# A change to a kernel

A Trainium2 kernel in Tile for eight cores. Each change is traced through the code before it is run; then its result is given, and at the end why.

## The inputs

From the reference program:

~~~python
kernel_name = 'mk_flamingo_gated_d1_seqx_r8_fe298c'
~~~

The reference program's inputs, by name, type and shape, before any split over the cores:

~~~text
x: bfloat16 [32, 56, 256]
ctx_2048: bfloat16 [32, 1500, 256]
g_xattn: bfloat16 [1]
g_ffn: bfloat16 [1]
L0_xattn_Wq: bfloat16 [256, 256]
L0_xattn_Wk: bfloat16 [256, 256]
L0_xattn_Wv: bfloat16 [256, 256]
L0_ffn_W_gate: bfloat16 [16, 256]
L0_ffn_W_qkv: bfloat16 [768, 256]
~~~

## The kernel

This version passes the check below.

~~~python
import concourse.bass as bass
import concourse.tile as tile
from concourse import mybir
BF = mybir.dt.bfloat16
F32 = mybir.dt.float32
U32 = mybir.dt.uint32
ACTF = mybir.ActivationFunctionType
ALU = mybir.AluOpType
AX = mybir.AxisListType
ENG = mybir.EngineType
NB = 4
NT = 56
D = 256
CT = 125
NCH = 12
NC = NB * NCH
GROUPS = [(0, 2), (2, 2), (4, 4), (8, 4)] + [(12 + 4 * i, 4) for i in range(9)]
NG = len(GROUPS)
LOC = {}
for _g, (_a, _n) in enumerate(GROUPS):
    for _k in range(_n):
        LOC[_a + _k] = (_g, _k)
SC8 = 8 ** -0.5
GS = 18
def input_shard_spec():
    ax = ("core_a", "core_b", "hbm")
    return {"x": (ax, None, None), "ctx_2048": (ax, None, None)}
def kernel(tc, ins, outs):
    with tc.manual_schedule(engines={ENG.PE, ENG.Activation, ENG.DVE, ENG.Pool}):
        body(tc, ins, outs)
def body(tc, ins, outs):
    nc = tc.nc
    x, ctx = ins["x"], ins["ctx_2048"]
    out = outs[0]
    Wq, Wk, Wv = ins["L0_xattn_Wq"], ins["L0_xattn_Wk"], ins["L0_xattn_Wv"]
    Wg, Wqkv = ins["L0_ffn_W_gate"], ins["L0_ffn_W_qkv"]
    with (
        tc.sbuf_pool(name="const", bufs=1) as cp,
        tc.sbuf_pool(name="work", bufs=2) as wp,
        tc.psum_pool(name="ps_s", bufs=3) as psS,
        tc.psum_pool(name="ps_x", bufs=1) as psX,
        tc.psum_pool(name="ps_y", bufs=1) as psY,
    ):
        nc.scalar.preload_act_table_set("natural_log_exp_and_others")
        ident = cp.tile([128, 128], BF, name="ident")
        nc.gpsimd.memset(ident[:], 1.0)
        nc.gpsimd.affine_select(out=ident[:], in_=ident[:], pattern=[[-1, 128]], compare_op=ALU.is_equal,
                                fill=0.0, base=0, channel_multiplier=1)
        ctx_sb = [cp.tile([CT, NCH, D], BF, name=f"ctx{b}") for b in range(NB)]
        xx = cp.tile([128, 2, D], BF, name="xx")
        xt = [xx[:, p] for p in range(2)]
        wcat = cp.tile([128, 2, 2, D], BF, name="wcat")
        wq_n = cp.tile([128, 2, D], BF, name="wq_n")
        wqkv_n = cp.tile([128, 6, D], BF, name="wqkv_n")
        wg_n = cp.tile([16, D], BF, name="wg_n")
        gx = cp.tile([128, 2], BF, name="gx")
        nc.vector.memset(xx[:], 0.0)
        warm = cp.tile([128, 512], BF, name="warm")
        nc.vector.memset(warm[:], 0.0)
        ctx_v = [ctx[b].rearrange("(p j) d -> p j d", j=NCH) for b in range(NB)]
        x_v = x[:].rearrange("(p b) n d -> b n p d", b=2)
        nc.sync.dma_start(out=ctx_sb[0][:, 0:2, :], in_=ctx_v[0][:, 0:2, :])
        nc.scalar.dma_start(out=xx[0:NT], in_=x_v[0])
        nc.scalar.dma_start(out=xx[64:64 + NT], in_=x_v[1])
        nc.sync.dma_start(out=wcat[:, 0], in_=Wk[:].rearrange("(i two) c -> i two c", two=2))
        nc.sync.dma_start(out=wcat[:, 1], in_=Wv[:].rearrange("(i two) c -> i two c", two=2))
        nc.scalar.dma_start(out=wq_n[:], in_=Wq[:].rearrange("(h i) c -> i h c", i=128))
        nc.sync.dma_start(out=ctx_sb[0][:, 2:4, :], in_=ctx_v[0][:, 2:4, :])
        nc.sync.dma_start(out=ctx_sb[0][:, 4:8, :], in_=ctx_v[0][:, 4:8, :])
        nc.sync.dma_start(out=ctx_sb[0][:, 8:, :], in_=ctx_v[0][:, 8:, :])
        nc.sync.dma_start(out=gx[:, 0:1], in_=ins["g_xattn"][:].unsqueeze(0).to_broadcast([128, 1]))
        nc.sync.dma_start(out=gx[:, 1:2], in_=ins["g_ffn"][:].unsqueeze(0).to_broadcast([128, 1]))
        for b in range(1, NB):
            nc.sync.dma_start(out=ctx_sb[b][:], in_=ctx_v[b])
        nc.sync.dma_start(out=wqkv_n[:], in_=Wqkv[:].rearrange("(h i) c -> i h c", i=128))
        nc.sync.dma_start(out=wg_n[:], in_=Wg[:])
        eps6 = cp.tile([128, 1], F32, name="eps6")
        nc.vector.memset(eps6[:], 1e-6)
        eps5 = cp.tile([128, 1], F32, name="eps5")
        nc.vector.memset(eps5[:], 1e-5)
        bm4 = cp.tile([128, 2, 2], BF, name="bm4")
        bm16 = cp.tile([128, 8], BF, name="bm16")
        with nc.allow_low_precision(reason="exact 0/1 masks"):
            nc.vector.tensor_reduce(bm4[:], ident[:].rearrange("p (j g d i) -> p g i j d", j=4, g=2, i=2), AX.XY, ALU.add)
            nc.vector.tensor_reduce(bm16[:], ident[:].rearrange("p (a d) -> p a d", a=8), AX.X, ALU.add)
        kT = [cp.tile([128, 2, n, 128], BF, name=f"kT{g}") for g, (_, n) in enumerate(GROUPS)]
        kv = [cp.tile([CT, n, 32, GS], BF, name=f"kv{g}") for g, (_, n) in enumerate(GROUPS)]
        for g in range(NG):
            nc.vector.memset(kv[g][:, :, 16:32, 16:17], 1.0)
        NP = 5
        P = [cp.tile([128, 32, 64], BF, name=f"P{i}") for i in range(NP)]
        for t in P:
            nc.gpsimd.memset(t[:, :, NT:64], 0.0)
        for g in range(NG):
            nc.gpsimd.memset(kT[g][:, :, :, CT:128], 0.0)
        qbd = [cp.tile([128, 2, 4, NT], BF, name=f"qbd{b}") for b in range(NB)]
        att = [cp.tile([128, 32, 8], F32, name=f"att{p}") for p in range(2)]
        for p in range(2):
            nc.gpsimd.memset(att[p][:], 0.0)
        acc = [cp.tile([128, 16, 17], F32, name=f"acc{b}") for b in range(NB)]
        def X(shape, dt, nm):
            return psX.tile(shape, dt, name=nm, tag="x")
        def Y(shape, dt, nm):
            return psY.tile(shape, dt, name=nm, tag="y")
        wps = Y([128, 512], F32, "warm")
        for _ in range(6):
            nc.tensor.matmul(wps[:], ident[:], warm[:], start=True, stop=True)
        wkvT = cp.tile([128, 4, 2, 128], BF, name="wkvT")
        wqT = cp.tile([128, 2, 2, 128], BF, name="wqT")
        def prep(srcs, dst, permute, alloc, eng):
            ps = alloc([128, 2, 2, 128], BF, "wt")
            for h in range(2):
                for c in range(2):
                    nc.tensor.transpose(ps[:, h, c], srcs[h][:, 128 * c:128 * c + 128], ident[:])
            if permute:
                eng(dst.rearrange("p h c (g d i) -> p (h c g) d i", d=8, i=2),
                    ps[:].rearrange("p h c (g i d) -> p (h c g) d i", i=2, d=8))
            else:
                eng(dst, ps[:])
        def rsqrt_(dst, src, scale, epst, n, tag):
            t = wp.tile([128, n], F32, name="rs" + tag)
            p = src.shape[0]
            nc.scalar.activation(t[0:p], src, ACTF.Ln, bias=epst[0:p], scale=scale)
            nc.scalar.activation(dst, t[0:p], ACTF.Exp, scale=-0.5)
        def qpath(p, alloc, evac):
            st = wp.tile([128, 6], F32, name="stq")
            mv = wp.tile([128, 2], F32, name="mvq")
            nc.vector.bn_stats(st[:], xt[p])
            nc.vector.bn_aggr(mv[:], st[:])
            yield
            rstd = wp.tile([128, 1], F32, name="rstdq")
            rsqrt_(rstd[:], mv[:, 1:2], 1.0, eps5, 1, "lnq")
            if p == 1:
                yield
            h = wp.tile([128, D], BF, name="hq")
            nc.vector.tensor_scalar(h[:], xt[p], mv[:, 0:1], rstd[:], ALU.subtract, ALU.mult)
            yield
            ps = alloc([128, 2, 128], BF, "hT")
            for c in range(2):
                nc.tensor.transpose(ps[:, c, :], h[:, 128 * c:128 * c + 128], ident[:])
            hT = wp.tile([128, 2, 128], BF, name="hTq")
            evac(hT[:], ps[:])
            yield
            ps = alloc([128, 2, 8, 8, 2], F32, "qps")
            for c in range(2):
                nc.tensor.matmul(ps[:], hT[:, c, :], wqT[:, :, c], start=(c == 0), stop=(c == 1))
            q = wp.tile([128, 16, 8, 2], F32, name="q_f", bufs=1)
            sq = wp.tile([128, 16, 8, 2], F32, name="q_sq", bufs=1)
            pq = ps[:].rearrange("p h g d i -> p (h g) d i")
            if p == 0:
                nc.scalar.activation(sq[:], pq, ACTF.Square)
                nc.vector.tensor_copy(q[:], pq)
            else:
                nc.vector.tensor_copy(q[:], pq)
                nc.gpsimd.tensor_tensor(sq[:], q[:], q[:], ALU.mult)
                yield
            ss = wp.tile([128, 16, 2], F32, name="q_ss")
            nc.vector.tensor_reduce(ss[:], sq[:].rearrange("p g d i -> p g i d"), AX.X, ALU.add)
            yield
            r = wp.tile([128, 16, 2], F32, name="q_r")
            rsqrt_(r[:].rearrange("p g i -> p (g i)"), ss[:].rearrange("p g i -> p (g i)"), 0.125, eps6, 32, "q")
            yield
            qh = wp.tile([128, 16, 8, 2], BF, name="q_h")
            (nc.vector if p == 0 else nc.gpsimd).tensor_tensor(
                qh[:], q[:], r[:].unsqueeze(2).to_broadcast([128, 16, 8, 2]), ALU.mult)
            yield
            pt = alloc([128, 2, 128], BF, "qT")
            qf = qh[:].rearrange("p g d i -> p (g d i)")
            for c in range(2):
                nc.tensor.transpose(pt[:, c, :], qf[:, 128 * c:128 * c + 128], ident[:])
            qT = wp.tile([128, 2, 128], BF, name="qT_sb")
            evac(qT[:], pt[:])
            for b2 in range(2):
                b = 2 * p + b2
                for c in range(2):
                    eng = nc.vector if (b, c) == (0, 0) else nc.gpsimd
                    eng.tensor_tensor(
                        qbd[b][:, c], qT[:, c, 64 * b2:64 * b2 + NT].unsqueeze(1).to_broadcast([128, 4, NT]),
                        bm4[:].rearrange("p g i -> p (g i)").unsqueeze(2).to_broadcast([128, 4, NT]), ALU.mult)
                if b == 0:
                    yield
            yield
        cTs, rss, kns = {}, {}, {}
        def st_T(G, alloc=None, evac=None):
            c0, n = GROUPS[G]
            b, k0 = c0 // NCH, c0 % NCH
            ps = (alloc or Y)([128, 2, n, 128], BF, "cT")
            for k in range(n):
                for c in range(2):
                    nc.tensor.transpose(ps[:, c, k, 0:CT], ctx_sb[b][:, k0 + k, 128 * c:128 * c + 128],
                                        ident[0:CT, 0:CT])
            cTs[G] = wp.tile([128, 2, n, CT], BF, name="cT_sb", bufs=3)
            (evac or nc.vector.tensor_copy)(cTs[G][:], ps[:, :, :, 0:CT])
            rss[G] = wp.tile([CT, n, 16, 2], F32, name="kss", bufs=3)
        def st_KV(u, alloc=None, mode="pool"):
            G, k = LOC[u]
            cT = cTs[G]
            ps = (alloc or X)([128, 32, 16], F32, "kvp")
            for c in range(2):
                nc.tensor.matmul(ps[0:CT], cT[:, c, k], wkvT[:, :, c], start=(c == 0), stop=(c == 1))
            kk = kv[G][:, k, 0:16, 0:16]
            sq = wp.tile([CT, 16, 8, 2], F32, name="ksq", bufs=2)
            if mode == "act":
                nc.scalar.activation(sq[:].rearrange("p g d i -> p g (d i)"), ps[0:CT, 0:16], ACTF.Square)
                nc.vector.tensor_copy(kk, ps[0:CT, 0:16])
                nc.vector.tensor_reduce(rss[G][:, k], sq[:].rearrange("p g d i -> p g i d"), AX.X, ALU.add)
                return lambda: nc.scalar.copy(kv[G][:, k, 16:32, 0:16], ps[0:CT, 16:32])
            if mode == "evac":
                nc.scalar.copy(kv[G][:, k, :, 0:16], ps[0:CT])
            else:
                nc.vector.tensor_copy(kv[G][:, k, :, 0:16], ps[0:CT])
            nc.gpsimd.tensor_tensor(sq[:].rearrange("p g d i -> p g (d i)"), kk, kk, ALU.mult)
            if mode == "last":
                return lambda: nc.vector.tensor_reduce(rss[G][:, k], sq[:].rearrange("p g d i -> p g i d"),
                                                       AX.X, ALU.add)
            t1 = wp.tile([CT, 16, 4, 2], F32, name="kt1", bufs=2)
            nc.gpsimd.tensor_tensor(t1[:], sq[:, :, 0:4], sq[:, :, 4:8], ALU.add)
            t2 = wp.tile([CT, 16, 2, 2], F32, name="kt2", bufs=2)
            nc.gpsimd.tensor_tensor(t2[:], t1[:, :, 0:2], t1[:, :, 2:4], ALU.add)
            nc.gpsimd.tensor_tensor(rss[G][:, k], t2[:, :, 0], t2[:, :, 1], ALU.add)
        rts = {}
        lns = {}
        def st_LN(G):
            n = GROUPS[G][1]
            lns[G] = wp.tile([CT, n * 32], F32, name="rsk")
            nc.scalar.activation(lns[G][:], rss[G][:].rearrange("p k g i -> p (k g i)"), ACTF.Ln, bias=eps6[0:CT],
                                 scale=0.125)
        def st_EX(G):
            rts[G] = wp.tile([CT, GROUPS[G][1], 16, 2], BF, name="kr_r", bufs=3)
            nc.scalar.activation(rts[G][:].rearrange("p k g i -> p (k g i)"), lns[G][:], ACTF.Exp, scale=-0.5)
        def st_LE(G):
            st_LN(G)
            st_EX(G)
        def st_mul(G):
            n = GROUPS[G][1]
            kn = wp.tile([CT, n, 16, 8, 2], BF, name="kn", bufs=2)
            kns[G] = kn
            for k in range(n):
                nc.vector.tensor_tensor(
                    kn[:, k], kv[G][:, k, 0:16, 0:16].rearrange("p g (d i) -> p g d i", i=2),
                    rts[G][:, k].unsqueeze(2).to_broadcast([CT, 16, 8, 2]), ALU.mult)
        def st_kT(G, alloc=None, evac=None):
            c0, n = GROUPS[G]
            ps = (alloc or Y)([128, 2, n, 128], BF, "kTp")
            for k in range(n):
                kf = kns[G][:, k].rearrange("p g d i -> p (g d i)")
                for h in range(2):
                    nc.tensor.transpose(ps[:, h, k, 0:CT], kf[:, 128 * h:128 * h + 128], ident[0:CT, 0:CT])
            (evac or nc.vector.tensor_copy)(kT[G][:, :, :, 0:CT], ps[:, :, :, 0:CT])
        pairs = {}
        def st_S(c):
            b = c // NCH
            pr = [psS.tile([128, 2, 512], F32, name="s", tag="s") for _ in range(2)]
            pairs[c] = pr
            for h in range(2):
                for j in range(4):
                    sl = slice(32 * j, 32 * j + 32)
                    nc.tensor.matmul(pr[j // 2][:, j % 2, 224 * h:224 * h + 224], kT[LOC[c][0]][sl, h, LOC[c][1]],
                                     qbd[b][sl, h].rearrange("p a n -> p (a n)"), start=(h == 0), stop=True,
                                     skip_group_check=True)
        def st_E(c, t):
            Pt = P[c % NP]
            nc.scalar.activation(
                Pt[:, 16 * t:16 * t + 16, 0:NT].rearrange("p (j s) n -> p j s n", j=2),
                pairs[c][t][:, :, 0:448].rearrange("p j (s n) -> p j s n", n=NT), ACTF.Exp, scale=SC8)
        def st_PV(c, n=2):
            b = c // NCH
            ps = Y([128, 16, 17], F32, "pv")
            first = True
            for cc in range(c, c + n):
                Pt = P[cc % NP]
                for j in range(4):
                    for h in range(2):
                        for g2 in range(2):
                            sidx = (j * 2 + h) * 2 + g2
                            gp = 8 * h + 2 * j + g2
                            nc.tensor.matmul(ps[:, gp], Pt[0:CT, 2 * sidx:2 * sidx + 2].rearrange("p a n -> p (a n)"),
                                             kv[LOC[cc][0]][:, LOC[cc][1], 16 + gp, 0:17], start=first,
                                             stop=(cc == c + n - 1),
                                             skip_group_check=True)
                            first = False
            if c % NCH == 0:
                nc.vector.tensor_copy(acc[b][:], ps[:])
            else:
                nc.vector.tensor_tensor(acc[b][:], ps[:], acc[b][:], ALU.add)
        def finish(b):
            p, b2 = b // 2, b % 2
            rec = wp.tile([128, 16], F32, name="rec")
            nc.vector.reciprocal(rec[:], acc[b][:, :, 16])
            av = att[p][:].rearrange("p (g two) d -> p g two d", two=2)
            for o in range(2):
                nc.vector.tensor_tensor(
                    av[64 * b2:64 * b2 + NT, :, o, :], acc[b][64 * o:64 * o + NT, :, 8 * o:8 * o + 8],
                    rec[64 * o:64 * o + NT].unsqueeze(2).to_broadcast([NT, 16, 8]), ALU.mult)
        tg = cp.tile([128, 2], F32, name="tg")
        cmask = cp.tile([128, 8, NT], BF, name="cmask")
        iota16 = cp.tile([128, 16], F32, name="iota16")
        ebuf = cp.tile([128, 16, 64], BF, name="ebuf")
        vbd = [cp.tile([128, 2, 17], BF, name=f"vbd{b2}") for b2 in range(2)]
        w2T = cp.tile([128, 2, 6, 128], BF, name="w2T")
        wgT = cp.tile([128, 2, 16], BF, name="wgT")
        def gates():
            gs = cp.tile([128, 2], F32, name="gs")
            nc.gpsimd.tensor_scalar(gs[:], gx[:], 0.0, 2.0, ALU.is_ge, ALU.mult)
            nc.gpsimd.tensor_scalar(gs[:], gs[:], -1.0, None, ALU.add)
            ga = cp.tile([128, 2], F32, name="ga")
            nc.gpsimd.tensor_tensor(ga[:], gx[:], gs[:], ALU.mult)
            yield
            ge = cp.tile([128, 2], F32, name="ge")
            nc.scalar.activation(ge[:], ga[:], ACTF.Exp, scale=-2.0)
            gl = cp.tile([128, 2], F32, name="gl")
            nc.scalar.activation(gl[:], ge[:], ACTF.Ln, bias=1.0)
            gd = cp.tile([128, 2], F32, name="gd")
            nc.scalar.activation(gd[:], gl[:], ACTF.Exp, scale=-1.0)
            yield
            gn = cp.tile([128, 2], F32, name="gn")
            nc.gpsimd.tensor_scalar(gn[:], ge[:], -1.0, 1.0, ALU.mult, ALU.add)
            nc.gpsimd.tensor_tensor(gn[:], gn[:], gs[:], ALU.mult)
            nc.gpsimd.tensor_tensor(tg[:], gn[:], gd[:], ALU.mult)
            yield
        def ffn_memsets():
            nc.gpsimd.memset(cmask[:], 0.0)
            for b2 in range(2):
                sl = slice(64 * b2, 64 * b2 + 64)
                nc.gpsimd.affine_select(out=cmask[sl], in_=cmask[sl], pattern=[[0, 8], [-1, NT]],
                                        compare_op=ALU.is_ge, fill=-1e30, base=0, channel_multiplier=1)
            nc.gpsimd.iota(iota16[:], pattern=[[1, 16]], base=0, channel_multiplier=0,
                           allow_small_or_imprecise_dtypes=True)
            nc.gpsimd.memset(ebuf[:], 0.0)
            for b2 in range(2):
                nc.gpsimd.memset(vbd[b2][:], 0.0)
                for o in range(2):
                    nc.gpsimd.memset(vbd[b2][64 * o:64 * o + 64, o, 16:17], 1.0)
        def prep_ffn(k0):
            ps = X([128, 2, 3, 128], BF, "wt")
            for ch in range(2):
                for k in range(3):
                    nc.tensor.transpose(ps[:, ch, k], wqkv_n[:, k0 + k, 128 * ch:128 * ch + 128], ident[:])
            nc.vector.tensor_copy(w2T[:, :, k0:k0 + 3], ps[:])
            if k0 == 0:
                ps = Y([128, 2, 16], BF, "wt")
                for ch in range(2):
                    nc.tensor.transpose(ps[:, ch], wg_n[:, 128 * ch:128 * ch + 128], ident[0:16, 0:16])
                nc.vector.tensor_copy(wgT[:], ps[:])
        def ffn(p, res):
            x1 = wp.tile([128, D], F32, name="x1")
            nc.vector.scalar_tensor_tensor(x1[:], att[p][:].rearrange("p h d -> p (h d)"), tg[:, 0:1], xt[p],
                                           ALU.mult, ALU.add)
            st = wp.tile([128, 6], F32, name="stf")
            mv = wp.tile([128, 2], F32, name="mvf")
            nc.vector.bn_stats(st[:], x1[:])
            nc.vector.bn_aggr(mv[:], st[:])
            yield
            rstd = wp.tile([128, 1], F32, name="rstdf")
            rsqrt_(rstd[:], mv[:, 1:2], 1.0, eps5, 1, "lnf")
            yield
            hb = wp.tile([128, D], BF, name="hf")
            nc.vector.tensor_scalar(hb[:], x1[:], mv[:, 0:1], rstd[:], ALU.subtract, ALU.mult)
            yield
            ps = X([128, 2, 128], BF, "hT")
            for c in range(2):
                nc.tensor.transpose(ps[:, c, :], hb[:, 128 * c:128 * c + 128], ident[:])
            hT = wp.tile([128, 2, 128], BF, name="hTf")
            nc.vector.tensor_copy(hT[:], ps[:])
            yield
            pg = Y([128, 2, 256], F32, "pg")
            for c in range(2):
                nc.tensor.matmul(pg[:, 1, 0:16], hT[:, c], wgT[:, c], start=(c == 0), stop=(c == 1))
            for h in range(2):
                for c in range(2):
                    nc.tensor.matmul(pg[:, 0, 128 * h:128 * h + 128], w2T[:, c, h], hT[:, c],
                                     start=(c == 0), stop=(c == 1))
            pkv = X([128, 2, 16, 16], F32, "pkv")
            for c in range(2):
                nc.tensor.matmul(pkv[:], hT[:, c], w2T[:, c, 2:6], start=(c == 0), stop=(c == 1))
            lg = wp.tile([128, 16], F32, name="lg")
            nc.vector.tensor_copy(lg[:], pg[:, 1, 0:16])
            mx = wp.tile([128, 8], F32, name="mx")
            nc.vector.max(mx[:], lg[:])
            mi = wp.tile([128, 8], U32, name="mi")
            nc.vector.max_index(mi[:], mx[:], lg[:])
            nmx = wp.tile([128, 1], F32, name="nmx")
            nc.vector.tensor_scalar(nmx[:], mx[:, 0:1], -1.0, None, ALU.mult)
            mif = wp.tile([128, 1], F32, name="mif")
            nc.vector.tensor_copy(mif[:], mi[:, 0:1])
            qTf = wp.tile([128, 2, 128], BF, name="qTf")
            if p == 0:
                nc.vector.tensor_copy(qTf[:].rearrange("p a b -> p (a b)"), pg[:, 0])
            else:
                nc.scalar.copy(qTf[:].rearrange("p a b -> p (a b)"), pg[:, 0])
            oh = wp.tile([128, 16], F32, name="oh")
            nc.vector.tensor_scalar(oh[:], iota16[:], mif[:], None, ALU.is_equal)
            tmp = wp.tile([128, 2, 16, 16], F32, name="ktmp", bufs=1)
            sel = wp.tile([128, 2, 16], F32, name="sel")
            def select(kq):
                nc.vector.tensor_tensor(tmp[:, kq], pkv[:, kq].rearrange("p h d -> p d h"),
                                        oh[:].unsqueeze(1).to_broadcast([128, 16, 16]), ALU.mult)
                nc.vector.tensor_reduce(sel[:, kq], tmp[:, kq], AX.X, ALU.add)
            select(0)
            krep = wp.tile([128, 8, 16], BF, name="krep")
            nc.vector.tensor_copy(krep[:], sel[:, 0:1, :].to_broadcast([128, 8, 16]))
            yield
            eg = wp.tile([128, 16], F32, name="eg")
            se = wp.tile([128, 1], F32, name="se")
            nc.scalar.activation(eg[:], lg[:], ACTF.Exp, bias=nmx[:], accum_out=se[:])
            yield
            pkT = Y([128, 128], BF, "pkT")
            nc.tensor.transpose(pkT[:], krep[:].rearrange("p a d -> p (a d)"), ident[:])
            kTs = wp.tile([128, 128], BF, name="kTs")
            nc.vector.tensor_copy(kTs[:], pkT[:])
            kbd = wp.tile([128, 2, 8, NT], BF, name="kbd", bufs=1)
            for b2 in range(2):
                nc.vector.tensor_tensor(
                    kbd[:, b2], kTs[:, 64 * b2:64 * b2 + NT].unsqueeze(1).to_broadcast([128, 8, NT]),
                    bm16[:].unsqueeze(2).to_broadcast([128, 8, NT]), ALU.mult)
            select(1)
            top1 = wp.tile([128, 1], F32, name="top1")
            nc.vector.reciprocal(top1[:], se[:])
            yield
            pas = [alloc([128, 448], F32, "pa") for alloc in (X, Y)]
            for h in range(2):
                nc.tensor.matmul(pas[h][:], ident[:], cmask[:], start=True, stop=False, skip_group_check=True)
                for b2 in range(2):
                    sl = slice(64 * b2, 64 * b2 + 64)
                    nc.tensor.matmul(pas[h][sl], qTf[:, h, sl], kbd[:, b2], start=False, stop=True,
                                     skip_group_check=True)
            for b2 in range(2):
                sl = slice(64 * b2, 64 * b2 + 64)
                for o in range(2):
                    nc.gpsimd.tensor_scalar(vbd[b2][64 * o:64 * o + 64, o, 0:16], sel[sl, 1], top1[sl], None, ALU.mult)
            am = wp.tile([128, 2, 8], F32, name="am")
            asb = wp.tile([128, 2, 8, NT], F32, name="asb", bufs=1)
            def soft(h):
                nc.scalar.activation(ebuf[:, 8 * h:8 * h + 8, 0:NT], asb[:, h], ACTF.Exp, scale=0.25)
            for h in range(2):
                pav = pas[h][:].rearrange("p (h k) -> p h k", k=NT)
                nc.vector.tensor_reduce(am[:, h], pav, AX.X, ALU.max)
                nc.vector.tensor_tensor(asb[:, h], pav, am[:, h].unsqueeze(2).to_broadcast([128, 8, NT]), ALU.subtract)
                if p == 1:
                    soft(h)
            yield
            if p == 0:
                soft(0)
                soft(1)
            yield
            pe = X([128, 8, 128], BF, "pe")
            ev = ebuf[:].rearrange("p (j two) k -> p j (two k)", two=2)
            eT = wp.tile([128, 8, 128], BF, name="eT", bufs=1)
            for j in range(8):
                nc.tensor.transpose(pe[:, j], ev[:, j], ident[:])
            for h in range(2):
                nc.vector.tensor_copy(eT[:, 4 * h:4 * h + 4], pe[:, 4 * h:4 * h + 4])
            yield
            py = Y([128, 8, 34], F32, "py")
            for j in range(8):
                for b2 in range(2):
                    sl = slice(64 * b2, 64 * b2 + 64)
                    nc.tensor.matmul(py[sl, j], eT[:, j, sl], vbd[b2][:].rearrange("p o e -> p (o e)"),
                                     start=True, stop=True)
            pyv = py[:].rearrange("p j (o e) -> p (j o) e", o=2)
            ry = wp.tile([128, 16], F32, name="ry")
            nc.vector.reciprocal(ry[:], pyv[:, :, 16])
            yn = wp.tile([128, 16, 16], F32, name="yn")
            nc.vector.tensor_tensor(yn[:], pyv[:, :, 0:16], ry[:].unsqueeze(2).to_broadcast([128, 16, 16]), ALU.mult)
            xo = wp.tile([128, D], BF, name="xo")
            nc.vector.scalar_tensor_tensor(xo[:], yn[:].rearrange("p h d -> p (h d)"), tg[:, 1:2], x1[:],
                                           ALU.mult, ALU.add)
            res[p] = xo
            yield
        every = [cp.tile([128, 8, D], BF, name=f"every{p}") for p in range(2)]
        out_v = out[:].rearrange("(r q b) n f -> q b n r f", q=2, b=2)
        def send(p, xo):
            with tc.collective(replica_groups=[list(range(8))], shared_outs=[every[p][:]], sems=1) as cc:
                (recv,) = cc.sems
                cc.remote_dma_broadcast_einops(every[p][:], xo[:], remote_sem=recv, repeat="R p f -> S p R f")
                cc.wait_inc(recv, 16, acquire=[every[p][:]])
            for b2 in range(2):
                nc.sync.dma_start(out=out_v[p, b2], in_=every[p][64 * b2:64 * b2 + NT])
        def S_(shape, dt, nm):
            return psS.tile(shape, dt, name=nm, tag="s")
        vcopy, acopy = nc.vector.tensor_copy, nc.scalar.copy
        q0 = qpath(0, S_, acopy)
        q1 = qpath(1, X, vcopy)
        ga = gates()
        ffn_memsets()
        next(q0)
        next(q0)
        st_T(0, S_, acopy)
        prep([wcat[:, 0, 0], wcat[:, 1, 0]], wkvT[:, 0:2], True, X, vcopy)
        prep([wcat[:, 0, 1], wcat[:, 1, 1]], wkvT[:, 2:4], False, Y, acopy)
        next(q0)
        prep([wq_n[:, 0], wq_n[:, 1]], wqT[:], True, S_, vcopy)
        v0 = st_KV(0, X, "act")
        v1 = st_KV(1, Y, "act")
        next(q0)
        st_LN(0)
        st_EX(0)
        v0()
        st_T(1, S_, acopy)
        next(q0)
        st_mul(0)
        next(q0)
        v1()
        v2 = st_KV(2, X, "act")
        v3 = st_KV(3, Y, "act")
        st_kT(0, S_, vcopy)
        next(q0)
        st_LN(1)
        st_EX(1)
        v2()
        v3()
        st_T(2, S_, acopy)
        st_mul(1)
        next(ga)
        st_KV(4, X, "evac")
        st_kT(1, Y, vcopy)
        st_KV(5, S_, "evac")
        res = {}
        f0, f1 = ffn(0, res), ffn(1, res)
        pre, mid, post, act = {}, {}, {}, {}
        def at(d, t, f, *a):
            d.setdefault(t, []).append((f, a))
        at(mid, 0, st_KV, 6)
        at(pre, 0, st_T, 3)
        at(mid, 0, st_KV, 7)
        at(post, 0, lambda: next(q0))
        at(post, 1, st_LE, 2)
        at(post, 1, st_mul, 2)
        at(pre, 2, st_kT, 2)
        for G in range(3, NG):
            A, n = GROUPS[G]
            if G > 3:
                at(pre, max(A - 12, 1), st_T, G)
            for k in range(n):
                at(mid, A - 8 + k if G > 3 else (1, 1, 2, 3)[k], st_KV, A + k)
            at(post, A - 3, st_LE, G)
            at(post, A - 3, st_mul, G)
            at(pre, A - 2, st_kT, G)
        for t in range(8, 20):
            at(post, t, lambda: next(q1, None))
        for t in (20, 22):
            at(post, t, lambda: next(ga))
        at(post, 40, prep_ffn, 0)
        at(post, 41, prep_ffn, 3)
        for t in (26, 28, 30, 42, 43, 44, 45, 46):
            at(post, t, lambda: next(f0))
        for t in (27, 43, 45):
            at(act, t, lambda: next(f0))
        tail_red = None
        for c in range(NC):
            st_S(c)
            st_E(c, 0)
            for f, a in post.get(c, []):
                if f is st_LE:
                    st_LN(*a)
            for f, a in act.get(c, []):
                f(*a)
            st_E(c, 1)
            for f, a in post.get(c, []):
                if f is st_LE:
                    st_EX(*a)
            for f, a in mid.get(c, []):
                u = a[0]
                r = f(u, None, "last" if u >= 8 and u % 4 == 3 else "pool")
            if c % 2 and c > 1:
                st_PV(c - 3, 2 if c < NC - 1 else 3)
                if c % NCH == 1:
                    finish((c - 13) // NCH)
            for f, a in pre.get(c, []):
                f(*a)
            if tail_red:
                tail_red()
            tail_red = r if c in mid else None
            for f, a in post.get(c, []):
                if f is not st_LE:
                    f(*a)
        st_PV(NC - 1, 1)
        finish(NB - 1)
        for _ in range(3):
            next(f1)
        for _ in f0:
            pass
        send(0, res[0])
        for _ in f1:
            pass
        send(1, res[1])
~~~

## The check

Each version is built for the chip and then run in the instruction-level simulator with its race detector on. The run must end, and the outputs must be finite and agree with the reference within bounds. A version can fail by a data race, a semaphore race, a deadlock, NaN or inf, wrong values, a read of memory that it has not written, or a refusal by the build. The simulator fills memory that was never written with NaN and refuses most reads of bytes that still belong to an earlier tile. Tile gives a tile its slot at its first write; tiles of one tag take their slots in the order in which the code first writes them, while other ready work may be reordered; a deadlock over slots is found when the kernel is built.

## Change 1, to the kernel above

~~~diff
--- before.py
+++ after.py
@@ -93,11 +93,15 @@
             nc.gpsimd.memset(t[:, :, NT:64], 0.0)
         for g in range(NG):
             nc.gpsimd.memset(kT[g][:, :, :, CT:128], 0.0)
+        bm16f = cp.tile([128, 8, NT], BF, name="bm16f")
+        nc.gpsimd.tensor_copy(bm16f[:], bm16[:].unsqueeze(2).to_broadcast([128, 8, NT]))
         qbd = [cp.tile([128, 2, 4, NT], BF, name=f"qbd{b}") for b in range(NB)]
         att = [cp.tile([128, 32, 8], F32, name=f"att{p}") for p in range(2)]
         for p in range(2):
             nc.gpsimd.memset(att[p][:], 0.0)
         acc = [cp.tile([128, 16, 17], F32, name=f"acc{b}") for b in range(NB)]
+        def S_(shape, dt, nm):
+            return psS.tile(shape, dt, name=nm, tag="s")
         def X(shape, dt, nm):
             return psX.tile(shape, dt, name=nm, tag="x")
         def Y(shape, dt, nm):
@@ -263,9 +267,9 @@
             nc.scalar.activation(
                 Pt[:, 16 * t:16 * t + 16, 0:NT].rearrange("p (j s) n -> p j s n", j=2),
                 pairs[c][t][:, :, 0:448].rearrange("p j (s n) -> p j s n", n=NT), ACTF.Exp, scale=SC8)
-        def st_PV(c, n=2):
+        def st_PV(c, n=2, alloc=None):
             b = c // NCH
-            ps = Y([128, 16, 17], F32, "pv")
+            ps = (alloc or Y)([128, 16, 17], F32, "pv")
             first = True
             for cc in range(c, c + n):
                 Pt = P[cc % NP]
@@ -363,18 +367,44 @@
             hT = wp.tile([128, 2, 128], BF, name="hTf")
             nc.vector.tensor_copy(hT[:], ps[:])
             yield
-            pg = Y([128, 2, 256], F32, "pg")
-            for c in range(2):
-                nc.tensor.matmul(pg[:, 1, 0:16], hT[:, c], wgT[:, c], start=(c == 0), stop=(c == 1))
-            for h in range(2):
+            tail = p == 1
+            AX_, AY_ = (S_, S_) if tail else (X, Y)
+            if tail:
+                pg = X([128, 16], F32, "pgate")
+                pq = Y([128, 2, 128], F32, "pqT")
+            pkv = AX_([128, 2, 16, 16], F32, "pkv")
+            if tail:
+                pas = [S_([128, 448], F32, "pa") for _ in range(2)]
+            def mm_gate():
                 for c in range(2):
-                    nc.tensor.matmul(pg[:, 0, 128 * h:128 * h + 128], w2T[:, c, h], hT[:, c],
-                                     start=(c == 0), stop=(c == 1))
-            pkv = X([128, 2, 16, 16], F32, "pkv")
-            for c in range(2):
-                nc.tensor.matmul(pkv[:], hT[:, c], w2T[:, c, 2:6], start=(c == 0), stop=(c == 1))
+                    nc.tensor.matmul(pg[:], hT[:, c], wgT[:, c], start=(c == 0), stop=(c == 1), skip_group_check=True)
+            def mm_q():
+                for h in range(2):
+                    for c in range(2):
+                        nc.tensor.matmul(pq[:, h], w2T[:, c, h], hT[:, c], start=(c == 0), stop=(c == 1),
+                                         skip_group_check=True)
+            def mm_kv(k0, k1):
+                for c in range(2):
+                    nc.tensor.matmul(pkv[:, k0:k1], hT[:, c], w2T[:, c, 2 + 2 * k0:2 + 2 * k1], start=(c == 0 and k0 == 0),
+                                     stop=(c == 1), skip_group_check=True)
+            def mm_mask(h):
+                nc.tensor.matmul(pas[h][:], ident[:], cmask[:], start=True, stop=False, skip_group_check=True)
+            if tail:
+                mm_gate()
+                mm_kv(0, 1)
+                mm_q()
+                mm_kv(1, 2)
+                mm_mask(0)
+                mm_mask(1)
+            else:
+                mm_kv(0, 2)
+                yield
+                pgq = Y([128, 272], F32, "pgq")
+                pg, pq = pgq[:, 256:272], pgq[:, 0:256].rearrange("p (h n) -> p h n", h=2)
+                mm_gate()
+                mm_q()
             lg = wp.tile([128, 16], F32, name="lg")
-            nc.vector.tensor_copy(lg[:], pg[:, 1, 0:16])
+            nc.vector.tensor_copy(lg[:], pg[:])
             mx = wp.tile([128, 8], F32, name="mx")
             nc.vector.max(mx[:], lg[:])
             mi = wp.tile([128, 8], U32, name="mi")
@@ -385,9 +415,9 @@
             nc.vector.tensor_copy(mif[:], mi[:, 0:1])
             qTf = wp.tile([128, 2, 128], BF, name="qTf")
             if p == 0:
-                nc.vector.tensor_copy(qTf[:].rearrange("p a b -> p (a b)"), pg[:, 0])
+                nc.vector.tensor_copy(qTf[:], pq[:])
             else:
-                nc.scalar.copy(qTf[:].rearrange("p a b -> p (a b)"), pg[:, 0])
+                nc.scalar.copy(qTf[:], pq[:])
             oh = wp.tile([128, 16], F32, name="oh")
             nc.vector.tensor_scalar(oh[:], iota16[:], mif[:], None, ALU.is_equal)
             tmp = wp.tile([128, 2, 16, 16], F32, name="ktmp", bufs=1)
@@ -412,14 +442,16 @@
             for b2 in range(2):
                 nc.vector.tensor_tensor(
                     kbd[:, b2], kTs[:, 64 * b2:64 * b2 + NT].unsqueeze(1).to_broadcast([128, 8, NT]),
-                    bm16[:].unsqueeze(2).to_broadcast([128, 8, NT]), ALU.mult)
+                    bm16f[:], ALU.mult)
             select(1)
             top1 = wp.tile([128, 1], F32, name="top1")
             nc.vector.reciprocal(top1[:], se[:])
             yield
-            pas = [alloc([128, 448], F32, "pa") for alloc in (X, Y)]
+            if not tail:
+                pas = [alloc([128, 448], F32, "pa") for alloc in (X, Y)]
+                mm_mask(0)
+                mm_mask(1)
             for h in range(2):
-                nc.tensor.matmul(pas[h][:], ident[:], cmask[:], start=True, stop=False, skip_group_check=True)
                 for b2 in range(2):
                     sl = slice(64 * b2, 64 * b2 + 64)
                     nc.tensor.matmul(pas[h][sl], qTf[:, h, sl], kbd[:, b2], start=False, stop=True,
@@ -443,15 +475,16 @@
                 soft(0)
                 soft(1)
             yield
-            pe = X([128, 8, 128], BF, "pe")
             ev = ebuf[:].rearrange("p (j two) k -> p j (two k)", two=2)
             eT = wp.tile([128, 8, 128], BF, name="eT", bufs=1)
-            for j in range(8):
-                nc.tensor.transpose(pe[:, j], ev[:, j], ident[:])
             for h in range(2):
+                if h == 0 or tail:
+                    pe = (X, Y)[h]([128, 8, 128], BF, "pe")
+                for j in range(4 * h, 4 * h + 4):
+                    nc.tensor.transpose(pe[:, j], ev[:, j], ident[:])
                 nc.vector.tensor_copy(eT[:, 4 * h:4 * h + 4], pe[:, 4 * h:4 * h + 4])
             yield
-            py = Y([128, 8, 34], F32, "py")
+            py = (S_ if tail else Y)([128, 8, 34], F32, "py")
             for j in range(8):
                 for b2 in range(2):
                     sl = slice(64 * b2, 64 * b2 + 64)
@@ -476,8 +509,6 @@
                 cc.wait_inc(recv, 16, acquire=[every[p][:]])
             for b2 in range(2):
                 nc.sync.dma_start(out=out_v[p, b2], in_=every[p][64 * b2:64 * b2 + NT])
-        def S_(shape, dt, nm):
-            return psS.tile(shape, dt, name=nm, tag="s")
         vcopy, acopy = nc.vector.tensor_copy, nc.scalar.copy
         q0 = qpath(0, S_, acopy)
         q1 = qpath(1, X, vcopy)
@@ -532,19 +563,19 @@
             if G > 3:
                 at(pre, max(A - 12, 1), st_T, G)
             for k in range(n):
-                at(mid, A - 8 + k if G > 3 else (1, 1, 2, 3)[k], st_KV, A + k)
-            at(post, A - 3, st_LE, G)
-            at(post, A - 3, st_mul, G)
+                at(mid, A - 9 + k if G > 3 else (1, 1, 2, 3)[k], st_KV, A + k)
+            at(post, A - 4, st_LE, G)
+            at(post, A - 4, st_mul, G)
             at(pre, A - 2, st_kT, G)
         for t in range(8, 20):
             at(post, t, lambda: next(q1, None))
         for t in (20, 22):
             at(post, t, lambda: next(ga))
+        at(post, 39, prep_ffn, 3)
         at(post, 40, prep_ffn, 0)
-        at(post, 41, prep_ffn, 3)
-        for t in (26, 28, 30, 42, 43, 44, 45, 46):
+        for t in (26, 28, 30, 41, 42, 44, 45, 46, 47):
             at(post, t, lambda: next(f0))
-        for t in (27, 43, 45):
+        for t in (27, 43, 46):
             at(act, t, lambda: next(f0))
         tail_red = None
         for c in range(NC):
@@ -574,7 +605,7 @@
             for f, a in post.get(c, []):
                 if f is not st_LE:
                     f(*a)
-        st_PV(NC - 1, 1)
+        st_PV(NC - 1, 1, X)
         finish(NB - 1)
         for _ in range(3):
             next(f1)
~~~

### Trace

1. Hunks in order.
 - `bm16f`: new const tile [128, 8, 56] BF (896 B per partition), filled by Pool from `bm16`; `S_` moves up.
 - `st_PV` gains `alloc`.
 - `ffn` middle: for p == 1, `pg` on tag x, `pq` on tag y, `pkv` and two `pas` on tag s. For p == 0, `pkv` on x, an extra `yield`, then one `pgq` on y. The matmuls move into `mm_*` helpers.
 - `qTf` copies read `pq`; `kbd` reads `bm16f`.
 - `pas` and the masks are made late only for p == 0.
 - `pe` is split over X and Y in the tail; `py` is on tag s in the tail.
 - Schedule: for G > 3 `st_KV` moves from A - 8 + k to A - 9 + k; `st_LE` and `st_mul` move from A - 3 to A - 4; `prep_ffn` and the f0 steps move.
 - The last `st_PV` uses X.

2. `bm16f`. Who writes `bm16` first? `nc.vector.tensor_reduce(bm16[:], ...)` stands earlier in the code and depends only on `ident`. Pool then reads SBUF with a broadcast and writes SBUF, so no PSUM operand appears. The large const tiles come to about 161 KB and the work tiles to about 42 KB, against roughly 213 KB usable; 896 B more still fits with several KiB spare.

3. f0 step count. The yields for p == 0 are: x1, rstd, hb, hT, the new one after `mm_kv(0, 2)`, krep, eg, top1, asb, soft, eT, xo: twelve. The calls number nine in `post` and three in `act`, also twelve. In time order: 26 x1, 27 act rstd, 28 hb, 30 hT, 41 pkv, 42 gate and q, 43 act eg, 44 kbd, 45 pas, 46 act soft, 46 pe, 47 py. The table activations land on the `act` slots, and no StopIteration arises.

4. Can X deadlock while `pkv` is held from 41 to `select(1)` at 44? X users nearby are `st_KV` for the last group (A = 44, so mid 35 to 38) and `prep_ffn` at 39 and 40. Nothing takes X between 41 and 44; the next is `pas[0]` at 45. On Y, `st_kT(12)` runs in pre 42 before `pgq`, `st_PV` at 43 needs only the `lg` and `qTf` copies, and `pkT` at 44 is copied at once. No cycle.

5. PSUM flags. In `pgq`, the gate pair ends before q's first `start=True` clears the bank's bits; the Trainium skill's PSUM page says that bits, not data, are cleared, so finished sums survive. In the tail, `mm_kv(1, 2)` never starts: its columns 256 to 511 lie in the same 2 KiB bank that `mm_kv(0, 1)` cleared, so c = 0 overwrites and c = 1 adds. `pas` begins with the mask at `start=True` and accumulates afterwards. All sound.

6. Tail slots on tag s, three of two banks each: `pkv`, `pas[0]`, `pas[1]` are first written in that order after the last score pair is consumed. `py` needs a fourth and takes the one freed by `select(1)`. `pe` on X follows the `lg` copy and on Y follows the `kTs` copy. The final `st_PV(NC - 1, 1, X)` follows the `eT` copies that release f0's `pe`. Closed.

7. The moved schedule, group by group, with `mid` as a dict of lists. G = 3 (A = 8) still uses `(1, 1, 2, 3)[k]`: units 8, 9, 10, 11 at c = 1, 1, 2, 3. G = 4 (A = 12) now uses A - 9 + k: units 12 to 15 at c = 3, 4, 5, 6. Formerly they were at 4 to 7. So `mid[3]` now holds [11, 12], the former added first. G = 5 uses 7 to 10, and later groups follow without overlap. Is `st_T` in time? `st_T(4)` is at pre 1, before c = 3; `st_T(5)` is at pre 4, before c = 7. Those sources exist.

8. What happens to two units in one c? The loop is `r = f(u, None, "last" if u >= 8 and u % 4 == 3 else "pool")`. Unit 11 satisfies the condition, so `st_KV` returns the lambda that does `nc.vector.tensor_reduce(rss[G][:, k], ...)`. Unit 12 runs next in pool mode and returns None, overwriting `r`. Then `tail_red = r if c in mid else None` stores None. The lambda for unit 11 is dropped. That mode returns before the `t1`, `t2` adds, so nothing else writes `rss[3][:, 3]`.
   Were earlier doubles harmless? At c = 0 units 6 and 7 are below 8, hence pool; at c = 1 units 8 and 9 are pool. Only c = 3 loses a reduction.

9. Who reads it? `post[4]` now contains `st_LE` for G = 3 (A - 4 = 4). At c = 4, between the two `st_E` calls, `st_LN(3)` issues `nc.scalar.activation(lns[G][:], rss[G][:].rearrange("p k g i -> p (k g i)"), ACTF.Ln, ...)` with n = 4, reading all 128 columns, including 96 to 127 for k = 3.
   Even a kept lambda would come late: `tail_red()` is called after `st_LN` within c = 4. For G = 4 the order holds: its last unit is at c = 6, the reduce at c = 7, `st_LN` at c = 8. So the early reading is confined to G = 3, and it is independent of the lost lambda.

10. What lies in those bytes? `rss` tiles share tag kss with three slots. Tiles 0 and 1 have n = 2 (256 B), tiles 2 and 3 have n = 4 (512 B). `rss[3]` reuses a freed slot, naturally tile 0's, whose bytes 384 to 511 were outside that 256 B tile and hence unwritten. Were it tile 2's slot, they would be another tile's leftovers. Under either assignment the current tile has not written them, on every schedule, since no writing instruction is emitted.

11. Consequence: NaN there would pass through Ln, Exp and `st_mul` into the normalised keys of chunk 11, so the later effect is a NaN, but the first event is the read itself.

12. Weighing: the PSUM and ffn rearrangement holds up. The certain fault is `st_LN(3)` at c = 4 reading `rss[3][:, 3]`, whose reduce was lost when `mid[3]` received units 11 and 12. The forecast is a failure by reading memory that was never written; a NaN report is the nearest alternative naming of the same fault.

Verdict before the run: it reads memory that it has not written, or goes out of bounds (chance of passing: 3 in 100).

### Result

The version read memory that it had not written, or went out of bounds.

~~~text
concourse.bass_interp.WorkerFailure: Worker process crashed during simulation: 1 (exit code 1), 2 (exit code 1), 3 (exit code 1), 4 (exit code 1), 5 (exit code 1), 6 (exit code 1), 7 (exit code 1), 8 (exit code 1)
Worker 1 raised RuntimeError: Attempt to read data for sbuf tensor kss_475 (id: 120) accessed memory that's partially uninitialized
(The other workers' errors are in this exception's `raised`, and on stderr.)
~~~

## Trying a fix

Steps 8 and 9 found it: `kss_475` is likely `rss[3]`, partly unwritten because unit 11's reduction was dropped. Even kept, it would follow `st_LN(3)`. Pool mode for unit 11 writes column 3 at c = 3, which cures both halves and keeps the moved schedule.

~~~diff
--- before.py
+++ after.py
@@ -593,5 +593,5 @@
             for f, a in mid.get(c, []):
                 u = a[0]
-                r = f(u, None, "last" if u >= 8 and u % 4 == 3 else "pool")
+                r = f(u, None, "last" if u >= 12 and u % 4 == 3 else "pool")
             if c % 2 and c > 1:
                 st_PV(c - 3, 2 if c < NC - 1 else 3)
~~~

Unit 11 now ends in the three Pool adds, issued before `st_LN(3)` at c = 4. Later last units stand alone in their c, are reduced at A - 5 and read at A - 4, so none is lost. No tile is added. The remaining risk is a PSUM fault in the rearranged `ffn` that the crash hid; its slot orders and twelve f0 steps close. Chance of passing: 88 in 100.

The patched version passed the check.

The pass confirms the cure: unit 11's sums are written by Pool at c = 3, ahead of `st_LN(3)`. Unit 11 is the only unit whose mode the patch alters, so `kss_475` was `rss[3]`. The patched version was not run on a chip. Given up are unit 11's `tensor_reduce` on the Vector engine and its deferral; both moves of the schedule stay. "No tile is added" holds for tags only: unit 11 now takes a `kt1` and a `kt2`. By the code, keeping every lambda and reading G = 3 at c = 5 would also do.

## Why change 1 failed

The deciding rule is the stated check: no read of memory that the version has not written. Before the change two facts protected these lines: `mid[3]` held unit 11 alone, so its lambda reached `tail_red`, and `st_LE` for G = 3 stood at A - 3 = 5, after the reduction at c = 4. The result on a chip would be at fault too, since by the code no instruction writes those sums, and `st_mul(3)` would scale chunk 11's keys by factors that Ln and Exp compute from whatever lies there.

The trace in hindsight. Step 8 decided it, with unit 12's None replacing unit 11's lambda in `r`; step 9 found the reader and the second, independent cause. The patched version has neither, since unit 11 no longer returns a lambda.

Step 10's "naturally tile 0's" slot is an assumption, and the step does not rest on it. The result settles the alternative that step 12 left open: the read was reported, not a NaN. Steps 2 to 6 hold in the patched version too, whose repair leaves that code alone.

To carry over. When a schedule shift lets two units share one loop trip, check any single variable that carries a deferred action out of that trip, and check that the deferred write is still emitted before its moved reader.
